# A change to a kernel

A Trainium2 kernel in raw Bass. Each change is traced through the code before it is run; then its result is given, and at the end why.

## The inputs

From the reference program:

~~~python
kernel_name = 'mk_flamingo_gated_d4_seqx_r8_b0d937'
~~~

The reference program's inputs, by name, type and shape:

~~~text
x: float32 [4, 256, 256]
ctx_1024: float32 [4, 256, 128]
g_xattn: float32 [4]
g_ffn: float32 [4]
L0_xattn_in_proj_w: float32 [256, 128]
L0_xattn_conv_w: float32 [256, 4]
L0_xattn_conv_b: float32 [256]
L0_xattn_x_proj_w: float32 [40, 256]
L0_xattn_dt_proj_w: float32 [256, 8]
L0_xattn_dt_proj_b: float32 [256]
L0_xattn_A_log: float32 [256, 16]
L0_xattn_D: float32 [256]
L0_ffn_w_gate: float32 [1024, 256]
L0_ffn_w_up: float32 [1024, 256]
L0_ffn_w_down: float32 [256, 1024]
L1_xattn_Wq: float32 [256, 2048]
L1_xattn_Wk: float32 [128, 2048]
L1_xattn_Wv: float32 [128, 2048]
L1_xattn_Wo: float32 [2048, 256]
L1_xattn_gq: float32 [128]
L1_xattn_gk: float32 [128]
L1_ffn_gate_w: float32 [16, 256]
L1_ffn_expert_gate_up: float32 [16, 352, 256]
L1_ffn_expert_down: float32 [16, 256, 176]
L1_ffn_shared_gate_up: float32 [1408, 256]
L1_ffn_shared_down: float32 [256, 704]
L1_ffn_shared_gate_vec: float32 [1, 256]
L2_xattn_Wq: float32 [128, 128]
L2_xattn_bq: float32 [128]
L2_xattn_Wk: float32 [128, 128]
L2_xattn_bk: float32 [128]
L2_ffn_W1: float32 [1024, 256]
L2_ffn_W2: float32 [256, 1024]
L2_ffn_W3: float32 [1024, 256]
L3_xattn_Wq: float32 [128, 128]
L3_xattn_bq: float32 [128]
L3_xattn_Wk: float32 [128, 128]
L3_xattn_bk: float32 [128]
L3_ffn_gate_weight: float32 [8, 256]
L3_ffn_gate_up_weights: float32 [8, 352, 256]
L3_ffn_down_weights: float32 [8, 256, 176]
L3_ffn_shared_gate_up: float32 [704, 256]
L3_ffn_shared_down: float32 [256, 352]
~~~

## The kernel

This version passes the check below. Parts that the changes do not touch are left out, as marked.

~~~python
def flamingo_kernel(nc, dram, out):
    import concourse.bass as bass
    from concourse import mybir
    from contextlib import ExitStack
    f32, bf16, f32r = mybir.dt.float32, mybir.dt.bfloat16, mybir.dt.float32r
    ALU, ACT = mybir.AluOpType, mybir.ActivationFunctionType
    AX = mybir.AxisListType.X
    P = 128
    DM, TOK, HALF = 256, 1024, 512
    NT, TH = TOK // P, HALF // P
    KC = DM // P
    NS = 16
    HEADS = 16
    HEADS2 = 2 * HEADS
    I0, I2 = 1024, 1024
    E1, F1, TOP1 = 16, 176, 4
    E3, F3, TOP3 = 8, 176, 2
    I1, I3 = 20 * F1, 10 * F3
    NJ = {1: -(-I1 // P), 2: I2 // P, 3: -(-I3 // P)}
    GU, WJ = 2 * KC * P, 2 * KC * P + DM
    J1A = 22
    MAGIC = 1.5 * 2.0 ** 23
    EPS = 1e-5
    SCALE = float(P) ** -0.5
    at = {"fixed": -(-nc.sbuf_base // 64) * 64}
    limit = nc.sbuf_usable_end
    def place(region, name, shape, dt=f32):
        size = 2 if dt == bf16 else 4
        for n in shape[1:]:
            size *= n
        size = -(-size // 64) * 64
        t = nc.alloc_sbuf_tensor_at(name, shape, dt, offset=at[region])
        at[region] += size
        assert at[region] <= limit, (name, at[region], limit)
        return t
# ... lines 36 to 46 left out
    ident = place("fixed", "ident_f", [P, P])
# ... lines 48 to 70 left out
    wvo = place("A1", "a1_wvo", [P, HEADS, DM])
# ... lines 72 to 74 left out
    aw = [place(f"AW{l}", f"am_w{n}{l}", [P, P]) for l in (2, 3) for n in "qk"]
    at["B"] = max(at["A1"], at["A2"])
    at["B0"] = at["B1"] = at["B3"] = at["B"]
    sel = {1: place("B1", "sel1", [96, NJ[1], P], bf16)}
    fr = {1: place("B1", "f1_router", [P, KC, 32])}
    f1a = place("B1", "f1_wa", [P, J1A, WJ])
    at["B1a"] = at["B1"]
    f1b = place("B1", "f1_wb", [P, NJ[1] - J1A, WJ])
    f3w = place("B3", "f3_w", [P, NJ[3], WJ])
    sel[3] = place("B3", "sel3", [96, NJ[3], P], bf16)
    fr[3] = place("B3", "f3_router", [P, KC, 32])
    w0raw = place("B0", "w0_raw", [P, 3, KC * I0])
    at["Bp"] = at["Bm"] = at["Bf"] = at["B0"]
    xpad0 = place("Bm", "m_xpad0", [P, 2, 2, DM + 3])
    u = [place("Bm", f"m_u{h}", [P, 2, HALF]) for h in range(2)]
    dlt = [place("Bm", f"m_delta{h}", [P, 2, HALF]) for h in range(2)]
    du0 = place("Bm", "m_du0", [P, 2, HALF])
    dA = [place("Bm", f"m_dA{i}", [P, 2, HALF]) for i in range(2)]
    dBu = [place("Bm", f"m_dBu{i}", [P, 2, HALF]) for i in range(2)]
    Bs = [place("Bm", f"m_Bs{i}", [P, HALF]) for i in range(3)]
    hst0 = place("Bm", "m_h", [P, 2, HALF])
    hC = [place("Bm", f"m_hC{i}", [P, 2, HALF]) for i in range(2)]
    bcs = [place("Bm", f"m_bc_split{h}", [96, HALF], bf16) for h in range(2)]
    zinv = place("Bm", "m_inv1", [P, 2, HALF])
    hst = [hst0, zinv]
    dts = zinv[0:8, 0, :]
    m_in = place("Bm", "m_in_w", [P, DM])
    m_bc = place("Bm", "m_bc_w", [P, 2, 96])
    m_dt = place("Bm", "m_dt_w", [P, 2, 8])
    m_dtw = place("Bm", "m_dtw", [8, DM])
    xq = [place("Bf", f"q_x{h}", [P, TH, DM], bf16) for h in range(2)]
    xqa = place("Bf", "q_xa", [P, TH, DM])
    xqT = [place("Bf", f"q_xT{h}", [P, KC, HALF], bf16) for h in range(2)]
    sg0 = [place("Bf", f"q_sg{i}", [P, I0]) for i in range(2)]
    h0 = [place("Bf", f"q_h{i}", [P, I0]) for i in range(2)]
    h0a = [place("Bf", f"q_ha{i}", [P, I0]) for i in range(2)]
    hq = place("Bf", "q_hq", [P, I0], bf16)
# ... lines 112 to 117 left out
    sel_bc = place("W0", "sel_bc", [96, 2 * NS, P], bf16)
# ... lines 119 to 122 left out
    PT = place("W1", "a_PT", [P, 2, HALF])
# ... lines 124 to 134 left out
    AQ = KC * P + P
# ... lines 136 to 158 left out
    SOFTPLUS = [(dA[0][:, :, :], dBu[0][:, :, :], hC[0][:, :, :], dA[1][:, :, :]),
                (hst0[:, :, :], dBu[1][:, :, :], hC[1][:, :, :], zinv[:, :, :])]
    BC_PARTS = [[Bs[h][0:96, 256 * p:256 * (p + 1)].bitcast(bf16) for p in range(2)] for h in range(2)]
    c_gate, c_cw, c_cb, c_dtb, c_al, c_D, c_gq, c_gk, c_b = 0, 8, 16, 18, 20, 52, 54, 55, 56
    stack = ExitStack()
    ps = stack.enter_context(nc.psum_tensor("psum", [P, 8, 512], f32))
    psb = ps[:, :, :].bitcast(bf16)
    sems = {}
    def S(name):
        if name not in sems:
            sems[name] = stack.enter_context(nc.semaphore(name))
        return sems[name]
    LOADS = [
# ... lines 172 to 185 left out
    ORDER = ["M", "F0", "A1", "F"]
    POOL_STEPS = [k for k, s in enumerate(ORDER) if s in ("M", "A1")]
    def begin(eng, k):
        if k:
            eng.wait_ge(S("pe_step"), k)
            eng.wait_ge(S("act_step"), k)
            eng.wait_ge(S("dve_step"), k)
            done = sum(1 for s in POOL_STEPS if s < k)
            if done:
                eng.wait_ge(S("pool_step"), done)
    def loaded(eng, *names):
        for n in names:
            group, count = load_count[n]
            eng.wait_ge(S("ld_" + group), count)
    def chain(eng, sem):
        n = [0]
        def link(ins):
            n[0] += 1
            ins.then_inc(S(sem), 1)
            eng.wait_ge(S(sem), n[0])
        return link
    def bc(ap, shape):
        return ap.to_broadcast(shape)
    gate_col = {"M": 0, "F0": 4, "A1": 1, "F1": 5, "A2": 2, "F2": 6, "A3": 3, "F3": 7}
# ... lines 210 to 215 left out
    FT = [(l, h, 2 * (l - 1) + h, j) for l in (1, 2, 3) for h in range(2) for j in range(NJ[l])]
    FN = len(FT)
    FIRST = [G0[l] + h * NJ[l] for l in (1, 2, 3) for h in range(2)] + [FN]
    ROUTED = [2 * NJ[1] if 2 * NJ[1] <= g < G0[3] else g if g < 2 * NJ[1] else g - 2 * NJ[2] for g in range(FN + 1)]
    beside = {}
    def put(place_, *what):
        beside.setdefault(place_, []).append(what)
    def put_norm(p, l, h, d=1):
        put(p, "stats", (f"F{l}", h))
        put(p + d, "normalise", (f"F{l}", h))
        put(p + 2 * d + 1, "xT", l, h, 0)
        put(p + 3 * d + 1, "xT", l, h, 1)
        if l != 2:
            put(p + 4 * d + 1, "logits", l, h)
            put(p + 5 * d + 1, "route", l, h)
            put(p + 7 * d + 1, "cmbT", l, h)
    def put_attention(p, l, h, d=1):
        put(p - 1, "residual", l - 1, h)
        put(p, "stats", (f"A{l}", h))
        put(p + 2 * d, "normalise", (f"A{l}", h))
        put(p + 3 * d, "aT", l, h, 0)
        put(p + 4 * d, "aT", l, h, 1)
        put(p + 5 * d, "apply", l, h, 0)
        put(p + 6 * d, "apply", l, h, 1)
        put_norm(p + 6 * d, l, h, d)
    def put_map(p, l):
        for s_ in range(14):
            put(p, "map", l, s_)
            if 2 <= s_ % 7 < 6:
                put(p + 1, "map_norm", l, s_)
                p += 2
            p += 2
# ... lines 248 to 252 left out
    for s_ in range(4):
        put(2 * FIRST[1] - 3 + 2 * s_, "mix", 2 * s_)
    put(2 * FIRST[1] + 6, "butterfly", 2)
    put(2 * FIRST[1] + 10, "butterfly", 4)
    put_attention(2 * FIRST[1] + 3, 2, 0, 4)
    put_map(2 * FIRST[1] + 12, 3)
    put_attention(2 * FIRST[2] + 3, 2, 1)
    put_attention(2 * FIRST[3] + 3, 3, 0)
    put(2 * FIRST[3] + 2, "router_w", 3)
    put_attention(2 * FIRST[4] + 3, 3, 1, 2)
    put(2 * FIRST[5] + 3, "residual", 3, 0)
    bank7 = [w for p in sorted(beside) for w in beside[p] if w[0] in ("xT", "logits", "cmbT", "map", "mix", "aT", "apply")]
    VALUE_AT = [2 * v for v in range(HEADS // 2)] + [NS + 6 + v for v in range(HEADS // 2)]
    def raw_w(l, j):
        if l == 1:
            return f1a[:, j, :] if j < J1A else f1b[:, j - J1A, :]
        return (f2w if l == 2 else f3w)[:, j, :]
    block = stack.enter_context(nc.Block())
    @block.sync
    def _(sp):
        reached = 0
        for name, dst, step, group in LOADS:
            if step > reached:
                if step == 4:
                    sp.wait_ge(S("f_wg"), G0[2])
                    sp.wait_ge(S("f_wd"), G0[2])
                    sp.wait_ge(S("f_cw"), G0[2])
                elif step == 0.5:
                    sp.wait_ge(S("wvo_copied"), HEADS // 2)
                else:
                    begin(sp, step)
# ... lines 284 to 291 left out
    def _(pe):
        mm = nc.tensor.matmul
        def transpose_norm(h, s, banks=(2, 3)):
            pe.wait_ge(S("ln_done"), ln_index[s])
            for c in range(KC):
                for t in range(TH):
                    last = nc.tensor.transpose(ps[:, banks[c], t * P:(t + 1) * P], xn[h][:, t, c * P:(c + 1) * P], ident[:, :])
            last.then_inc(S("xT_psum"), 1)
        def mm3(out, wh, wl, xh, xl, start, stop, **kw):
            mm(out, wh, xh, start=start, stop=False, **kw)
            mm(out, wh, xl, start=False, stop=False, **kw)
            return mm(out, wl, xh, start=False, stop=stop, **kw)
        def ssm(k):
# ... lines 305 to 324 left out
            def broadcast_B(g):
                if g:
                    pe.wait_ge(S("m_Bcopy"), g)
                mm(ps[:, 2, :], sel_bc[:, g % NS, :], bcs[g // NS][:, :], start=True, stop=True).then_inc(S("m_B"), 1)
            def output(h):
                pe.wait_ge(S("m_yz"), h + 1)
                for t in range(TH):
                    b, lb = t // 2, t % 2
                    for e in range(2):
                        last = nc.tensor.transpose(ps[:, 4 + t // 2, (t % 2) * DM + e * P:(t % 2) * DM + (e + 1) * P],
                                                   u[h][:, e, b * DM + lb * P:b * DM + (lb + 1) * P], ident[:, :])
                return last
            loaded(pe, "wvT0", "wo0")
            broadcast_B(0)
            broadcast_B(1)
            broadcast_B(2)
            for g in range(2 * NS + 1):
                if g:
                    pe.wait_ge(S("m_hC"), g)
                if g < 2 * NS:
                    mm(ps[:, 3, :], sel_bc[:, NS + g % NS, :], bcs[g // NS][:, :], start=True, stop=True).then_inc(S("m_C"), 1)
                if g + 3 < 2 * NS:
                    broadcast_B(g + 3)
                if g:
                    if g == NS + 1:
                        pe.wait_ge(S("m_y_read"), 1)
                    for e in range(2):
                        last = mm(ps[:, e, :], ident[:, :], hC[(g - 1) % 2][:, e, :], start=(g - 1) % NS == 0, stop=(g - 1) % NS == NS - 1)
                    last.then_inc(S("m_y"), 1)
                if g in VALUE_AT:
                    v = VALUE_AT.index(g)
                    if v == HEADS // 2:
                        loaded(pe, "wvT1", "wo1")
                        pe.wait_ge(S("m_res"), 1)
                    if v >= 2:
                        pe.wait_ge(S("wvo_copied"), v - 1)
                    if v == 3:
                        pe.wait_ge(S("w_scales"), 1)
                    mm(ps[:, 4 + v % 2, 0:DM], wvT[:, v % (HEADS // 2), :], wo[:, v % (HEADS // 2), :], start=True, stop=True).then_inc(S("wvo_psum"), 1)
                if g == 5:
                    pe.wait_ge(S("wvo_copied"), 2)
                    pe.wait_ge(S("wabs_part"), 1)
                    pe.wait_ge(S("ones_set"), 1)
                    mm(ps[:, 5, 256:259], ones[:, :], wabs[:, 0:3], start=True, stop=True).then_inc(S("wabs_sum"), 1)
                if g == NS + 2:
                    pe.wait_ge(S("wvo_copied"), HEADS // 2)
                    output(0).then_inc(S("m_out"), 1)
            pe.wait_ge(S("wvo_copied"), HEADS)
            output(1).then_inc(S("pe_step"), 1)
        def ffn0(k):
            def inputs(h):
                pe.wait_ge(S("q_xq"), h + 1)
                for c in range(KC):
                    for t in range(TH):
                        last = nc.tensor.transpose(psb[:, 2, c * HALF + t * P:c * HALF + (t + 1) * P],
                                                   xq[h][:, t, c * P:(c + 1) * P], identb[:, :])
                last.then_inc(S("q_xTp"), 1)
            def gate_up(t):
# ... lines 383 to 385 left out
                for n in range(2):
                    for w, b0, free in ((0, 3, "q_sg"), (1, 5, "q_h")):
# ... lines 388 to 391 left out
                        for c in range(KC):
                            last = mm(ps[:, b0 + n, :], xqT[h][:, c, (t % TH) * P:(t % TH + 1) * P],
                                      w0q[w][:, c * I0 + n * 512:c * I0 + (n + 1) * 512], start=c == 0, stop=c == KC - 1)
                        last.then_inc(S("q_gate" if w == 0 else "q_up"), 1)
            def down(t):
                pe.wait_ge(S("q_hT"), t + 1)
                if t >= 2:
                    pe.wait_ge(S("q_out"), t - 1)
                if t == 0:
                    pe.wait_ge(S("w0_ready"), 3)
                for j in range(I0 // P):
                    last = mm(ps[:, t % 2, 0:DM], hqT[:, j, :], w0q[2][:, j * DM:(j + 1) * DM], start=j == 0, stop=j == I0 // P - 1)
                last.then_inc(S("q_down"), 1)
            def hidden_T(t):
                pe.wait_ge(S("q_hq"), t + 1)
                if t:
                    pe.wait_ge(S("q_hT"), t)
                for j in range(I0 // P):
                    last = nc.tensor.transpose(psb[:, 7, j * P:(j + 1) * P], hq[:, j * P:(j + 1) * P], identb[:, :])
                last.then_inc(S("q_hTp"), 1)
# ... lines 412 to 448 left out
            def norm_transpose(i):
                pe.wait_ge(S("a_qsq"), i + 1)
                pe.wait_ge(S("a_ql"), i + 1)
                for t in range(TH):
                    last = mm(ps[:, 6, t:t + 1], qsq[:, t * P:(t + 1) * P], ones[:, 0:1], start=True, stop=True)
                last.then_inc(S("a_qn"), 1)
                pe.wait_ge(S("a_ktok"), i + 1)
                for t in range(TH):
                    last = nc.tensor.transpose(ps[:, 7, t * P:(t + 1) * P], ktok[:, t * P:(t + 1) * P], ident[:, :])
                last.then_inc(S("a_kt"), 1)
# ... lines 459 to 513 left out
        def use_bank7(w):
            n = bank7.index(w)
            if n:
                pe.wait_ge(S("b7_free"), n)
# ... lines 518 to 575 left out
        def ffns(k):
# ... lines 577 to 593 left out
            def combine(g):
                l, h, q, j = FT[g]
                if l == 2:
                    return
                if j == 0:
                    pe.wait_ge(S("b7_free"), bank7.index(("cmbT", l, h)) + 1)
                    loaded(pe, f"sel{l}")
                if ROUTED[g]:
                    pe.wait_ge(S("f_h"), ROUTED[g])
                mm(ps[:, 6, :], sel[l][:, j, :], cmbT[h][:, :], start=True, stop=True).then_inc(S("f_cw"), 1)
            def down(g):
                l, h, q, j = FT[g]
                if j == 0 and q:
                    pe.wait_ge(S("x_added"), q)
                pe.wait_ge(S("f_wd"), g + 1)
                pe.wait_ge(S("f_hl"), g + 1)
                for t in range(TH):
                    sl = slice(t * P, (t + 1) * P)
                    last = mm3(ps[:, t // 2, (t % 2) * DM:(t % 2 + 1) * DM], hh[g % 2][:, sl], hl[g % 2][:, sl],
                               wdh[g % 3][:, :], wdl[g % 3][:, :], j == 0 and t % 2 == 0, j == NJ[l] - 1, skip_group_check=True)
                last.then_inc(S("f_down"), 1)
# ... lines 615 to 637 left out
    def _(act):
        A = nc.scalar.activation
        link = chain(act, "act_chain")
        def copy(out_, in_):
            return A(out_, in_, ACT.Copy)
        def parts(i):
            if i >= 2:
                act.wait_ge(S("a_q"), i - 1)
                act.wait_ge(S("a_w"), i - 1)
            copy(awh[i % 2][:, 0:KC * P].rearrange("p (c n) -> p c n", c=KC), wq[:, :, (i % HEADS) * P:(i % HEADS + 1) * P])
            copy(awh[i % 2][:, KC * P:AQ], wk[:, (i % HEADS) * P:(i % HEADS + 1) * P]).then_inc(S("a_wh"), 1)
        def norm_T(n, banks, dst):
            act.wait_ge(S("xT_psum"), n)
            for c in range(KC):
                last = copy(dst[:, c, :], ps[:, banks[c], :])
            last.then_inc(S("xT_hi"), 1)
        def ssm(k):
# ... lines 655 to 669 left out
            def sum_weights(i):
                loaded(act, "w0raw")
                return A(w_values[:, :], w0raw[:, i, :], ACT.Abs, accum_out=wabs[:, i:i + 1])
            for h in range(2):
                act.wait_ge(S("m_dbl"), h + 1)
                if h:
                    act.wait_ge(S("m_dpre"), h)
                copy(dts[:, :], ps[0:8, 3 + 4 * h, :]).then_inc(S("m_dts"), 1)
                copy(BC_PARTS[h][0], ps[0:96, 2 + 4 * h, :]).then_inc(S("m_p1"), 1)
                if h:
                    for i in range(2):
# ... lines 681 to 694 left out
                y, w, lnw, inv = SOFTPLUS[h]
                act.wait_ge(S("m_w"), h + 1)
                A(lnw, w, ACT.Ln).then_inc(S("m_ln"), 1)
            for h in range(2):
                y, w, lnw, inv = SOFTPLUS[h]
                act.wait_ge(S("m_ln"), h + 1)
                A(inv, lnw, ACT.Exp, scale=-1.0).then_inc(S("m_lnw"), 1)
            def copy_B(g):
                act.wait_ge(S("m_B"), g + 1)
                if g >= 3:
                    act.wait_ge(S("m_dBu"), g - 2)
                copy(Bs[g % 3][:, :], ps[:, 2, :]).then_inc(S("m_Bcopy"), 1)
            act.wait_ge(S("m_bcs"), 2)
            copy_B(0)
            copy_B(1)
            link(sum_weights(1))
            sum_weights(2).then_inc(S("wabs_part"), 1)
            for g in range(2 * NS):
                h, n = g // NS, g % NS
                if n == 0:
                    act.wait_ge(S("m_du"), h + 1)
                for e in range(2):
                    if g:
                        act.wait_ge(S("m_h"), 2 * (g - 1) + e + 1)
                    A(ps[:, 6 + e, :].rearrange("p (b l) -> p b l", b=2)[:, :, 1:DM],
                      dlt[h][:, e, :].rearrange("p (b l) -> p b l", b=2)[:, :, 1:DM],
                      ACT.Exp, scale=negA[:, e, n:n + 1]).then_inc(S("m_dA"), 1)
                    if e == 0 and g + 2 < 2 * NS:
                        copy_B(g + 2)
                if g - 2 in VALUE_AT:
                    v = VALUE_AT.index(g - 2)
                    act.wait_ge(S("wvo_psum"), v + 1)
                    copy(wvo[:, v, :], ps[:, 4 + v % 2, 0:DM]).then_inc(S("wvo_copied"), 1)
            act.wait_ge(S("w_scales"), 1)
            for i in range(3):
                link(A(w0raw[:, i, :], w0raw[:, i, :], ACT.Identity, scale=winv[:, i:i + 1], bias=magic[:, :]))
                A(w0raw[:, i, :], w0raw[:, i, :], ACT.Identity, bias=nmagic[:, :]).then_inc(S("w0_round"), 1)
            copy(scratch[:, 0:8], tg[:, :]).then_inc(S("act_step"), 1)
        def ffn0(k):
            def inputs(h):
                act.wait_ge(S("q_xTp"), h + 1)
                copy(xqT[h][:, :, :].rearrange("p c t -> p (c t)"), psb[:, 2, :]).then_inc(S("q_xT"), 1)
            inputs(0)
            for t in range(NT + 2):
                if t < NT:
                    if t % TH == 0:
# ... lines 741 to 749 left out
                if t == NT - 2:
                    copy(ch[:, :], ctxT[:, :]).then_inc(S("a_ch"), 1)
                    loaded(act, "wq", "wk")
                    parts(0)
# ... lines 754 to 761 left out
                if t >= 2:
                    act.wait_ge(S("q_hTp"), t - 1)
                    if t >= 3:
                        act.wait_ge(S("q_down"), t - 2)
                    copy(hqT[:, :, :].rearrange("p j t -> p (j t)"), psb[:, 7, :]).then_inc(S("q_hT"), 1)
            copy(scratch[:, 0:8], tg[:, :]).then_inc(S("act_step"), 1)
        def attn1(k):
            def value_parts(i):
                if i >= 2:
                    act.wait_ge(S("a_out"), i - 1)
                copy(voh[i % 2][:, :], wvo[:, i % HEADS, :]).then_inc(S("a_voh"), 1)
            def squares(i):
                act.wait_ge(S("a_k"), i + 1)
                if i:
                    act.wait_ge(S("a_qn"), i)
                A(ksq[:, :], ps[:, 7, :], ACT.Square).then_inc(S("a_ksq"), 1)
                act.wait_ge(S("a_q"), i + 1)
                act.wait_ge(S("a_rks"), i + 1)
                A(qsq[:, :], ps[:, 6, :], ACT.Square).then_inc(S("a_qsq"), 1)
                if i > 1:
                    act.wait_ge(S("a_s"), i - 1)
                copy(qh[i % 2][:, :], ps[:, 6, :]).then_inc(S("a_qh"), 1)
            def keys_hi(i):
                act.wait_ge(S("a_kt"), i + 1)
                act.wait_ge(S("gqk_ready"), 1)
                A(kh[:, :], ps[:, 7, :], ACT.Copy, scale=gqk[:, :]).then_inc(S("a_kh"), 1)
            def ac_hi(i):
                act.wait_ge(S("a_ac"), i + 1)
                if i:
                    act.wait_ge(S("a_out"), i)
                copy(ah[:, :], ps[:, 4, :]).then_inc(S("a_ah"), 1)
            norm_T(1, (6, 7), xTh)
            squares(0)
            keys_hi(0)
            for i in range(HEADS2 + 1):
# ... lines 797 to 806 left out
                if i:
                    act.wait_ge(S("a_pt"), i)
                    if i > 1:
                        act.wait_ge(S("a_ac"), i - 1)
                    copy(PT[:, :, :], ps[:, 4:6, :]).then_inc(S("a_pts"), 1)
                if i + 1 < HEADS2:
                    keys_hi(i + 1)
# ... lines 814 to 824 left out
            ac_hi(HEADS2 - 1)
            copy(scratch[:, 0:8], tg[:, :]).then_inc(S("act_step"), 1)
        def bank7_put(w):
            act.wait_ge(S("b7_put"), bank7.index(w) + 1)
        def side(place_):
            for w in beside.get(place_, ()):
                kind = w[0]
                if kind == "xT":
                    _, l, h, c = w
                    bank7_put(w)
                    copy(xTp[h][0][:, c, :], ps[:, 7, :]).then_inc(S("f_xT_hi"), 1)
                elif kind == "aT":
                    bank7_put(w)
                    copy(xnT[:, w[3], :], ps[:, 7, :]).then_inc(S("b7_free"), 1)
                elif kind == "route":
                    _, l, h = w
# ... lines 841 to 859 left out
            def gu_hi(g):
                l, h, q, j = FT[g]
                if j == 0:
                    loaded(act, {1: "f1a", 2: "f2w", 3: "f3w"}[l])
                if l == 1 and j == J1A:
                    loaded(act, "f1b")
                if g >= 2:
                    act.wait_ge(S("f_gu"), g - 1)
                copy(wgh[g % 2][:, :], raw_w(l, j)[:, 0:GU]).then_inc(S("f_wgh"), 1)
            def d_hi(g):
                l, h, q, j = FT[g]
                if l == 2 and j == 0:
                    act.wait_ge(S("w2_mixed"), 2)
                if g >= 3:
                    act.wait_ge(S("f_down"), g - 2)
                copy(wdh[g % 3][:, :], raw_w(l, j)[:, GU:WJ]).then_inc(S("f_wdh"), 1)
            def rows_hi(g):
                if FT[g][0] == 2:
                    act.wait_ge(S("f_m"), g + 1)
                else:
                    act.wait_ge(S("f_h"), ROUTED[g] + 1)
                if g >= 2:
                    act.wait_ge(S("f_down"), g - 1)
                copy(hh[g % 2][:, :], sg[g % 2][:, :]).then_inc(S("f_hh"), 1)
# ... lines 884 to 917 left out
    def _(dve):
        V = nc.vector
        link = chain(dve, "dve_chain")
        n_tail = [0]
        def stats(h):
            n_tail[0] += 1
            for t in range(TH):
                last = V.bn_stats(bst[:, t, :], x[:, h * TH + t, :])
            link(last)
            for t in range(TH):
                last = V.bn_aggr(mv[:, t, :], bst[:, t, :])
            link(last)
            V.tensor_scalar(ve[:, :], mv[:, :, 1], EPS, None, ALU.add).then_inc(S("ln_var"), 1)
        def normalise(h, dst):
            dve.wait_ge(S("ln_rstd"), n_tail[0])
            for t in range(TH):
                last = V.tensor_scalar(dst[:, t, :], x[:, h * TH + t, :], mv[:, t, 0:1], rstd[:, t:t + 1],
                                       ALU.subtract, ALU.mult)
            last.then_inc(S("ln_done"), 1)
        def tail(h):
            stats(h)
            normalise(h, xn[h])
        def residual(s, h, bank=0):
            xv = x[:, h * TH:(h + 1) * TH, :].rearrange("p t d -> p (t d)")
            c = gate_col[s]
            link(V.scalar_tensor_tensor(xv, ps[:, bank:bank + 2, :].rearrange("p a n -> p (a n)"), tg[:, c:c + 1], xv, ALU.mult, ALU.add))
        def x_lo(n, banks, hi, lo):
            dve.wait_ge(S("xT_hi"), n)
            for c in range(KC):
                last = V.tensor_tensor(lo[:, c, :], ps[:, banks[c], :], hi[:, c, :].bitcast(f32), ALU.subtract)
            last.then_inc(S("xT_ready"), 1)
        def quantise_weights():
            dve.wait_ge(S("wabs_sum"), 1)
            link(V.tensor_scalar(wscale[:, :], ps[:, 5, 256:259], 1.0 / (DM * I0), EPS, ALU.mult, ALU.add))
            V.reciprocal(winv[:, :], wscale[:, :]).then_inc(S("w_scales"), 1)
            dve.wait_ge(S("w_scales"), 1)
        def quantise(i):
            dve.wait_ge(S("w0_round"), i + 1)
            V.tensor_scalar(w0q[i][:, :], w0raw[:, i, :], 1.0, -1.0, ALU.min, ALU.max).then_inc(S("w0_ready"), 1)
            dve.wait_ge(S("w0_ready"), i + 1)
        def ssm(k):
# ... lines 959 to 968 left out
            for h in range(2):
                dve.wait_ge(S("m_xcopy"), h + 1)
                other = (dA[0], dA[1])[h]
                for e in range(2):
                    for c in range(4):
# ... lines 974 to 981 left out
                        else:
                            V.scalar_tensor_tensor(dst, src, w, prev, ALU.mult, ALU.add).then_inc(S("m_conv"), 1)
            loaded(dve, "x")
            tail(0)
            for h in range(2):
# ... lines 987 to 993 left out
                V.tensor_copy(bcs[h][32:64, :], p2[32:64, :])
                V.tensor_copy(bcs[h][64:96, :], r2[64:96, :]).then_inc(S("m_bcs"), 1)
                dve.wait_ge(S("m_bcs"), h + 1)
                if h == 0:
                    tail(1)
            for h in range(2):
                y, w, lnw, inv = SOFTPLUS[h]
                dve.wait_ge(S("m_ex"), h + 1)
                V.tensor_scalar(w, y, 1.0, None, ALU.add).then_inc(S("m_w"), 1)
                dve.wait_ge(S("m_w"), h + 1)
                link(V.scalar_tensor_tensor(du[h][:, :, :], w, 1.0, y, ALU.subtract, ALU.subtract))
# ... lines 1005 to 1008 left out
            def delta(h):
                y, w, lnw, inv = SOFTPLUS[h]
                dve.wait_ge(S("m_lnw"), h + 1)
                link(V.tensor_tensor(du[h][:, :, :], du[h][:, :, :], inv, ALU.mult))
                link(V.tensor_tensor(dlt[h][:, :, :], dlt[h][:, :, :], du[h][:, :, :], ALU.subtract))
                if h == 0:
                    for e in range(2):
                        V.memset(ps[:, 6 + e, :].rearrange("p (b l) -> p b l", b=2)[:, :, 0:1], 0.0)
                V.tensor_tensor(du[h][:, :, :], dlt[h][:, :, :], u[h][:, :, :], ALU.mult).then_inc(S("m_du"), 1)
            delta(0)
            delta(1)
            def gated(h):
                dve.wait_ge(S("m_y"), (h + 1) * NS)
                for e in range(2):
                    last = V.scalar_tensor_tensor(dlt[h][:, e, :], u[h][:, e, :], small[:, c_D + e:c_D + e + 1], ps[:, e, :], ALU.mult, ALU.add)
                last.then_inc(S("m_y_read"), 1)
                dve.wait_ge(S("m_y_read"), h + 1)
                dve.wait_ge(S("m_z"), h + 1)
                for e in range(2):
                    last = V.tensor_tensor(u[h][:, e, :].rearrange("p (b l) -> p b l", b=2), dlt[h][:, e, :].rearrange("p (b l) -> p b l", b=2),
                                           xn[h][:, :, :].rearrange("p (b e) l -> p e b l", e=2)[:, e], ALU.mult)
                last.then_inc(S("m_yz"), 1)
            for g in range(2 * NS + 1):
                if g < 2 * NS:
                    dve.wait_ge(S("m_dBu"), g + 1)
                    if g >= 2:
                        dve.wait_ge(S("m_hC"), g - 1)
                    for e in range(2):
                        dve.wait_ge(S("m_dA"), 2 * g + e + 1)
                        V.tensor_tensor_scan(hst[g % 2][:, e, :], ps[:, 6 + e, :], dBu[g % 2][:, e, :], 0.0, ALU.mult, ALU.add).then_inc(S("m_h"), 1)
                if g:
                    dve.wait_ge(S("m_h"), 2 * g)
                    dve.wait_ge(S("m_C"), g)
                    if g >= 3:
                        dve.wait_ge(S("m_y"), g - 2)
                    V.tensor_tensor(hC[(g - 1) % 2][:, :, :], hst[(g - 1) % 2][:, :, :], bc(ps[:, 3, :].unsqueeze(1), [P, 2, HALF]),
                                    ALU.mult).then_inc(S("m_hC"), 1)
                if g == 6:
                    quantise_weights()
                if g == NS + 1:
                    gated(0)
                if g == NS + 4:
                    dve.wait_ge(S("m_out"), 1)
                    residual("M", 0, 4)
                    V.tensor_copy(scratch[:, 12:13], epsc[:, :]).then_inc(S("m_res"), 1)
                if g == NS + 5:
                    stats(0)
                if g == NS + 8:
                    normalise(0, xn[0])
            gated(1)
            quantise(0)
            dve.wait_ge(S("pe_step"), k + 1)
            residual("M", 1, 4)
            V.tensor_copy(scratch[:, 8:9], epsc[:, :]).then_inc(S("dve_step"), 1)
        def ffn0(k):
            def quantise_x(h):
                q = qs[h]
                am_, s_, r_, su = q[:, 4:8], q[:, 8:12], q[:, 12:16], q[:, 16:20]
                link(V.tensor_reduce(am_, xn[h][:, :, :], AX, ALU.max, apply_absolute_value=True))
                link(V.tensor_scalar(s_, am_, 1.0 / 127.0, EPS, ALU.mult, ALU.add))
# ... lines 1069 to 1077 left out
            def output(t):
                dve.wait_ge(S("q_down"), t + 1)
                V.scalar_tensor_tensor(x[:, t, :], ps[:, t % 2, 0:DM], qs[t // TH][:, 20 + t % TH:21 + t % TH], x[:, t, :],
                                       ALU.mult, ALU.add).then_inc(S("q_out"), 1)
            def within_8_bits(t):
                dve.wait_ge(S("q_r"), t + 1)
                if t:
                    dve.wait_ge(S("q_hTp"), t)
                V.tensor_scalar(hq[:, :], h0a[t % 2][:, :], 127.0, -128.0, ALU.min, ALU.max).then_inc(S("q_hq"), 1)
# ... lines 1087 to 1125 left out
        def attn1(k):
            x_lo(1, (6, 7), xTh, xTl)
            stats(1)
            def key_norms(i):
                dve.wait_ge(S("a_ksq"), i + 1)
                if i:
                    dve.wait_ge(S("a_rk"), i)
                V.tensor_reduce(rks[:, :], ksq[:, :].rearrange("p (t d) -> p t d", t=TH), AX, ALU.add).then_inc(S("a_rks"), 1)
            def queries_lo(i):
                dve.wait_ge(S("a_qh"), i + 1)
                V.tensor_tensor(ql[i % 2][:, :], ps[:, 6, :], qh[i % 2][:, :].bitcast(f32), ALU.subtract).then_inc(S("a_ql"), 1)
            def keys_scaled(i):
                dve.wait_ge(S("a_rk"), i + 1)
                if i:
                    dve.wait_ge(S("a_kt"), i)
                V.tensor_tensor(ktok[:, :].rearrange("p (t d) -> p t d", t=TH), ps[:, 7, :].rearrange("p (t d) -> p t d", t=TH),
                                bc(rk[:, :].unsqueeze(2), [P, TH, P]), ALU.mult).then_inc(S("a_ktok"), 1)
            def query_norms(i):
                dve.wait_ge(S("a_qn"), i + 1)
                if i:
                    dve.wait_ge(S("a_rq"), i)
                V.tensor_copy(rqs[:, :], ps[:, 6, 0:TH]).then_inc(S("a_rqs"), 1)
            def keys_lo(i):
                dve.wait_ge(S("a_kh"), i + 1)
                V.scalar_tensor_tensor(kl[:, :], ps[:, 7, :], gqk[:, :], kh[:, :].bitcast(f32), ALU.mult, ALU.subtract).then_inc(S("a_kT"), 1)
            def ac_lo(i):
                dve.wait_ge(S("a_ah"), i + 1)
                V.tensor_tensor(al[:, :], ps[:, 4, :], ah[:, :].bitcast(f32), ALU.subtract).then_inc(S("a_al"), 1)
# ... lines 1154 to 1195 left out
        def take_logits(l, h):
            e = E1 if l == 1 else E3
            nl = e + 1 if l == 1 else e
            V.tensor_copy(rl[:, :, 0:nl], ps[:, 7, 0:TH * 32].rearrange("p (t n) -> p t n", t=TH)[:, :, 0:nl]).then_inc(S("b7_free"), 1)
            dve.wait_ge(S("b7_free"), bank7.index(("logits", l, h)) + 1)
            V.memset(rp[:, :, e:24], -1.0)
            link(V.tensor_reduce(rc[:, 0, :], rl[:, :, 0:e], AX, ALU.max))
            V.tensor_tensor(rw[:, :, 0:e], rl[:, :, 0:e], bc(rc[:, 0, :].unsqueeze(2), [P, TH, e]), ALU.subtract).then_inc(S("f_shift"), 1)
# ... lines 1204 to 1231 left out
        def bank7_put(w):
            dve.wait_ge(S("b7_put"), bank7.index(w) + 1)
# ... lines 1234 to 1309 left out
            def weighted(g):
                dve.wait_ge(S("f_m"), g + 1)
                dve.wait_ge(S("f_cw"), ROUTED[g] + 1)
                V.tensor_tensor(sg[g % 2][:, :], sg[g % 2][:, :], ps[:, 6, :], ALU.mult).then_inc(S("f_h"), 1)
# ... lines 1314 to 1347 left out
    def _(pool):
        G = nc.gpsimd
        n_rstd = [0]
        def rstd_of():
            n_rstd[0] += 1
            pool.wait_ge(S("ln_var"), n_rstd[0])
            G.tensor_tensor(rstd[:, :], ve[:, :], mhalf[:, :], ALU.pow).then_inc(S("ln_rstd"), 1)
        def parts(i):
            pool.wait_ge(S("a_wh"), i + 1)
            G.tensor_tensor(awl[i % 2][:, 0:KC * P].rearrange("p (c n) -> p c n", c=KC), wq[:, :, (i % HEADS) * P:(i % HEADS + 1) * P],
                            awh[i % 2][:, 0:KC * P].bitcast(f32).rearrange("p (c n) -> p c n", c=KC), ALU.subtract)
            G.tensor_tensor(awl[i % 2][:, KC * P:AQ], wk[:, (i % HEADS) * P:(i % HEADS + 1) * P], awh[i % 2][:, KC * P:AQ].bitcast(f32),
                            ALU.subtract).then_inc(S("a_w"), 1)
        def context_lo():
            pool.wait_ge(S("a_ch"), 1)
            G.tensor_tensor(cl[:, :], ctxT[:, :], ch[:, :].bitcast(f32), ALU.subtract).then_inc(S("a_ctx"), 1)
        def value_parts(i):
            pool.wait_ge(S("a_voh"), i + 1)
            G.tensor_tensor(vol[i % 2][:, :], wvo[:, i % HEADS, :], voh[i % 2][:, :].bitcast(f32), ALU.subtract).then_inc(S("a_vol"), 1)
        def norms(i):
            pool.wait_ge(S("a_rks"), i + 1)
            if i:
                pool.wait_ge(S("a_ktok"), i)
            G.tensor_scalar(rk[:, :], rks[:, :], 1.0 / P, EPS, ALU.mult, ALU.add).then_inc(S("a_rk_var"), 1)
            pool.wait_ge(S("a_rk_var"), i + 1)
            G.tensor_tensor(rk[:, :], rk[:, :], mhalf[:, :], ALU.pow).then_inc(S("a_rk"), 1)
        def norm_q(i):
            pool.wait_ge(S("a_rqs"), i + 1)
            if i > 1:
                pool.wait_ge(S("a_exp"), i - 1)
            G.tensor_scalar(rq[i % 2][:, :], rqs[:, :], 1.0 / P, EPS, ALU.mult, ALU.add).then_inc(S("a_rq_var"), 1)
            pool.wait_ge(S("a_rq_var"), i + 1)
            G.tensor_tensor(rq[i % 2][:, :], rq[i % 2][:, :], mhalf[:, :], ALU.pow).then_inc(S("a_rq"), 1)
        def gu_lo(g):
            l, h, q, j = FT[g]
            pool.wait_ge(S("f_wgh"), g + 1)
            G.tensor_tensor(wgl[g % 2][:, :], raw_w(l, j)[:, 0:GU], wgh[g % 2][:, :].bitcast(f32), ALU.subtract).then_inc(S("f_wg"), 1)
        def d_lo(g):
            l, h, q, j = FT[g]
            pool.wait_ge(S("f_wdh"), g + 1)
            G.tensor_tensor(wdl[g % 3][:, :], raw_w(l, j)[:, GU:WJ], wdh[g % 3][:, :].bitcast(f32), ALU.subtract).then_inc(S("f_wd"), 1)
        def router_lo(l):
            pool.wait_ge(S("r_wh"), 1 if l == 1 else 2)
            G.tensor_tensor(wrl[:, :, :], fr[l][:, :, :], wrh[:, :, :].bitcast(f32), ALU.subtract).then_inc(S("r_w"), 1)
        def side(place_):
            for w in beside.get(place_, ()):
                if w[0] == "stats":
                    rstd_of()
                elif w[0] == "router_w":
                    router_lo(3)
        pool.wait_ge(S("mhalf_set"), 1)
        rstd_of()
        rstd_of()
        for k, s in enumerate(ORDER):
# ... lines 1402 to 1408 left out
            if s == "A1":
# ... lines 1410 to 1413 left out
                for i in range(HEADS2 + 1):
# ... lines 1415 to 1422 left out
                    if i < HEADS2:
                        pool.wait_ge(S("a_ri"), i + 1)
                        G.tensor_tensor(Pm[i % 2][:, :, :], Pm[i % 2][:, :, :], bc(ri[:, :].unsqueeze(2), [P, TH, DM]), ALU.mult).then_inc(S("a_pn"), 1)
                    if i == HEADS + 2:
                        rstd_of()
                pool.wait_ge(S("a_pn"), HEADS2)
                G.tensor_copy(scratch[:, 16:17], mhalf[:, 0:1]).then_inc(S("pool_step"), 1)
                continue
# ... lines 1431 to 1434 left out
                gu_lo(1)
                d_lo(0)
                for g in range(FN):
                    side(2 * g)
                    if g + 2 < FN:
                        gu_lo(g + 2)
                    if g + 1 < FN:
                        d_lo(g + 1)
                    side(2 * g + 1)
                continue
            if s == "M":
                begin(pool, k)
                for g in range(2 * NS):
                    pool.wait_ge(S("m_Bcopy"), g + 1)
                    pool.wait_ge(S("m_du"), g // NS + 1)
                    if g >= 2:
                        pool.wait_ge(S("m_h"), 2 * (g - 1))
                    G.tensor_tensor(dBu[g % 2][:, :, :], du[g // NS][:, :, :], bc(Bs[g % 3][:, :].unsqueeze(1), [P, 2, HALF]),
                                    ALU.mult).then_inc(S("m_dBu"), 1)
                    if g == NS + 7:
                        rstd_of()
                pool.wait_ge(S("m_dBu"), 2 * NS)
                G.tensor_copy(scratch[:, 16:17], mhalf[:, 0:1]).then_inc(S("pool_step"), 1)
    stack.close()
def kernel(**inputs):
    import numpy as np
    import ml_dtypes
    import concourse.bacc as bacc
    from concourse import mybir
    from concourse.bass_utils import run_bass_kernel_spmd
    f = {k: np.asarray(v) for k, v in inputs.items()}
    P = 128
    def rows(w):
        return w.reshape(-1, P, w.shape[1]).transpose(1, 0, 2)
    def pad_rows(w):
        n = -(-w.shape[0] // P) * P
        return np.concatenate([w, np.zeros((n - w.shape[0], w.shape[1]), w.dtype)])
# ... lines 1472 to 1483 left out
    def selector(owner, width, parts, rows_=96):
        s = np.zeros((rows_, width), np.float32)
        for p in parts:
            s[p + owner, np.arange(width)] = 1.0
        return s.astype(ml_dtypes.bfloat16)
    def experts(e, fdim, shared_width):
        n = e * fdim + shared_width
        owner = np.minimum(np.arange(n) // fdim, e)
        full = -(-n // P) * P
        s = np.zeros((96, full), ml_dtypes.bfloat16)
        s[:, :n] = selector(owner, n, (0, 32, 64))
        return s.reshape(96, -1, P)
# ... lines 1496 to 1501 left out
    def tiles(gate, up, down):
        n = -(-gate.shape[0] // P)
        g, u_, d = (pad_rows(w) for w in (gate, up, down))
        gu = [w.reshape(n, P, 2, P).transpose(3, 0, 2, 1).reshape(P, n, 256) for w in (g, u_)]
        return np.concatenate(gu + [d.reshape(n, P, 256).transpose(1, 0, 2)], 2)
    def experts_and_shared(gu, shared_gu, down, shared_down):
        w, ws = gu.shape[1] // 2, shared_gu.shape[0] // 2
        gate, up = (np.concatenate([gu[:, p * w:(p + 1) * w].reshape(-1, 256), shared_gu[p * ws:(p + 1) * ws]]) for p in (0, 1))
        return tiles(gate, up, np.concatenate([down.transpose(0, 2, 1).reshape(-1, 256), shared_down.T]))
    def router(w):
        return rows(np.concatenate([w, np.zeros((32 - w.shape[0], 256), w.dtype)]).T)
# ... lines 1513 to 1535 left out
    for name, a in arrays.items():
        a = np.ascontiguousarray(a)
        given["in_" + name] = a
        t = nc.dram_tensor("in_" + name, a.shape, mybir.dt.from_np(a.dtype), kind="ExternalInput").ap()
        dram[name] = t
    out = nc.dram_tensor("out_x", (P, 8, 256), mybir.dt.float32, kind="ExternalOutput").ap()
# ... lines 1542 to 1545 left out
~~~

## The check

Each version is built for the chip and then run in the instruction-level simulator with its race detector on. The run must end, and the outputs must be finite and agree with the reference within bounds. A version can fail by a data race, a semaphore race, a deadlock, NaN or inf, wrong values, a read of memory that it has not written, or a refusal by the build. The simulator fills memory that was never written with NaN and refuses most reads of bytes that still belong to an earlier tile.

## Change 1, to the kernel above

~~~diff
--- before.py
+++ after.py
@@ -84,7 +84,8 @@
     sel[3] = place("B3", "sel3", [96, NJ[3], P], bf16)
     fr[3] = place("B3", "f3_router", [P, KC, 32])
     w0raw = place("B0", "w0_raw", [P, 3, KC * I0])
-    at["Bp"] = at["Bm"] = at["Bf"] = at["B0"]
+    at["Bp"] = at["Bm"] = at["Bf"] = at["Bc"] = at["B0"]
+    Cs = place("Bc", "m_Cs", [P, HALF])
     xpad0 = place("Bm", "m_xpad0", [P, 2, 2, DM + 3])
     u = [place("Bm", f"m_u{h}", [P, 2, HALF]) for h in range(2)]
     dlt = [place("Bm", f"m_delta{h}", [P, 2, HALF]) for h in range(2)]
@@ -96,7 +97,8 @@
     hC = [place("Bm", f"m_hC{i}", [P, 2, HALF]) for i in range(2)]
     bcs = [place("Bm", f"m_bc_split{h}", [96, HALF], bf16) for h in range(2)]
     zinv = place("Bm", "m_inv1", [P, 2, HALF])
-    hst = [hst0, zinv]
+    hst = [hst0, zinv, dA[0]]
+    hC.append(dA[1])
     dts = zinv[0:8, 0, :]
     m_in = place("Bm", "m_in_w", [P, DM])
     m_bc = place("Bm", "m_bc_w", [P, 2, 96])
@@ -262,7 +264,10 @@
     put_attention(2 * FIRST[4] + 3, 3, 1, 2)
     put(2 * FIRST[5] + 3, "residual", 3, 0)
     bank7 = [w for p in sorted(beside) for w in beside[p] if w[0] in ("xT", "logits", "cmbT", "map", "mix", "aT", "apply")]
-    VALUE_AT = [2 * v for v in range(HEADS // 2)] + [NS + 6 + v for v in range(HEADS // 2)]
+    POOL_HC = [g for g in range(2 * NS) if g % 2 == 0]
+    def pool_hc(g):
+        return sum(1 for r in POOL_HC if r < g)
+    VALUE_AT = [2 * v for v in range(HEADS // 2)] + [NS + 7 + v for v in range(HEADS // 2)]
     def raw_w(l, j):
         if l == 1:
             return f1a[:, j, :] if j < J1A else f1b[:, j - J1A, :]
@@ -338,18 +343,23 @@
             broadcast_B(0)
             broadcast_B(1)
             broadcast_B(2)
-            for g in range(2 * NS + 1):
-                if g:
-                    pe.wait_ge(S("m_hC"), g)
-                if g < 2 * NS:
-                    mm(ps[:, 3, :], sel_bc[:, NS + g % NS, :], bcs[g // NS][:, :], start=True, stop=True).then_inc(S("m_C"), 1)
+            for g in range(2 * NS + 2):
                 if g + 3 < 2 * NS:
                     broadcast_B(g + 3)
-                if g:
-                    if g == NS + 1:
+                if g < 2 * NS:
+                    if g:
+                        pe.wait_ge(S("m_hC"), g)
+                    if pool_hc(g):
+                        pe.wait_ge(S("m_Ccopy"), pool_hc(g))
+                    mm(ps[:, 3, :], sel_bc[:, NS + g % NS, :], bcs[g // NS][:, :], start=True, stop=True).then_inc(S("m_C"), 1)
+                if g >= 2:
+                    if g == NS + 2:
                         pe.wait_ge(S("m_y_read"), 1)
+                    pe.wait_ge(S("m_hC"), g - 1)
+                    if pool_hc(g - 1):
+                        pe.wait_ge(S("m_hCp"), pool_hc(g - 1))
                     for e in range(2):
-                        last = mm(ps[:, e, :], ident[:, :], hC[(g - 1) % 2][:, e, :], start=(g - 1) % NS == 0, stop=(g - 1) % NS == NS - 1)
+                        last = mm(ps[:, e, :], ident[:, :], hC[(g - 2) % 3][:, e, :], start=(g - 2) % NS == 0, stop=(g - 2) % NS == NS - 1)
                     last.then_inc(S("m_y"), 1)
                 if g in VALUE_AT:
                     v = VALUE_AT.index(g)
@@ -366,7 +376,7 @@
                     pe.wait_ge(S("wabs_part"), 1)
                     pe.wait_ge(S("ones_set"), 1)
                     mm(ps[:, 5, 256:259], ones[:, :], wabs[:, 0:3], start=True, stop=True).then_inc(S("wabs_sum"), 1)
-                if g == NS + 2:
+                if g == NS + 3:
                     pe.wait_ge(S("wvo_copied"), HEADS // 2)
                     output(0).then_inc(S("m_out"), 1)
             pe.wait_ge(S("wvo_copied"), HEADS)
@@ -704,6 +714,11 @@
                 if g >= 3:
                     act.wait_ge(S("m_dBu"), g - 2)
                 copy(Bs[g % 3][:, :], ps[:, 2, :]).then_inc(S("m_Bcopy"), 1)
+            def copy_C(g):
+                act.wait_ge(S("m_hC"), g + 1)
+                if pool_hc(g):
+                    act.wait_ge(S("m_hCp"), pool_hc(g))
+                copy(Cs[:, :], ps[:, 3, :]).then_inc(S("m_Ccopy"), 1)
             act.wait_ge(S("m_bcs"), 2)
             copy_B(0)
             copy_B(1)
@@ -721,10 +736,15 @@
                       ACT.Exp, scale=negA[:, e, n:n + 1]).then_inc(S("m_dA"), 1)
                     if e == 0 and g + 2 < 2 * NS:
                         copy_B(g + 2)
+                if g - 2 in POOL_HC:
+                    copy_C(g - 2)
                 if g - 2 in VALUE_AT:
                     v = VALUE_AT.index(g - 2)
                     act.wait_ge(S("wvo_psum"), v + 1)
                     copy(wvo[:, v, :], ps[:, 4 + v % 2, 0:DM]).then_inc(S("wvo_copied"), 1)
+            copy_C(2 * NS - 2)
+            act.wait_ge(S("wvo_psum"), HEADS)
+            copy(wvo[:, HEADS - 1, :], ps[:, 4 + (HEADS - 1) % 2, 0:DM]).then_inc(S("wvo_copied"), 1)
             act.wait_ge(S("w_scales"), 1)
             for i in range(3):
                 link(A(w0raw[:, i, :], w0raw[:, i, :], ACT.Identity, scale=winv[:, i:i + 1], bias=magic[:, :]))
@@ -1031,29 +1051,33 @@
             for g in range(2 * NS + 1):
                 if g < 2 * NS:
                     dve.wait_ge(S("m_dBu"), g + 1)
-                    if g >= 2:
-                        dve.wait_ge(S("m_hC"), g - 1)
+                    if g >= 3:
+                        dve.wait_ge(S("m_hC"), g - 2)
+                        dve.wait_ge(S("m_hCp"), pool_hc(g - 2))
                     for e in range(2):
                         dve.wait_ge(S("m_dA"), 2 * g + e + 1)
-                        V.tensor_tensor_scan(hst[g % 2][:, e, :], ps[:, 6 + e, :], dBu[g % 2][:, e, :], 0.0, ALU.mult, ALU.add).then_inc(S("m_h"), 1)
+                        V.tensor_tensor_scan(hst[g % 3][:, e, :], ps[:, 6 + e, :], dBu[g % 2][:, e, :], 0.0, ALU.mult, ALU.add).then_inc(S("m_h"), 1)
                 if g:
                     dve.wait_ge(S("m_h"), 2 * g)
                     dve.wait_ge(S("m_C"), g)
-                    if g >= 3:
-                        dve.wait_ge(S("m_y"), g - 2)
-                    V.tensor_tensor(hC[(g - 1) % 2][:, :, :], hst[(g - 1) % 2][:, :, :], bc(ps[:, 3, :].unsqueeze(1), [P, 2, HALF]),
-                                    ALU.mult).then_inc(S("m_hC"), 1)
+                    if g >= 4:
+                        dve.wait_ge(S("m_y"), g - 3)
+                    if g - 1 in POOL_HC:
+                        V.tensor_tensor(hC[(g - 1) % 3][:, 0, :], hst[(g - 1) % 3][:, 0, :], ps[:, 3, :], ALU.mult).then_inc(S("m_hC"), 1)
+                    else:
+                        V.tensor_tensor(hC[(g - 1) % 3][:, :, :], hst[(g - 1) % 3][:, :, :], bc(ps[:, 3, :].unsqueeze(1), [P, 2, HALF]),
+                                        ALU.mult).then_inc(S("m_hC"), 1)
                 if g == 6:
                     quantise_weights()
-                if g == NS + 1:
+                if g == NS + 2:
                     gated(0)
-                if g == NS + 4:
+                if g == NS + 5:
                     dve.wait_ge(S("m_out"), 1)
                     residual("M", 0, 4)
                     V.tensor_copy(scratch[:, 12:13], epsc[:, :]).then_inc(S("m_res"), 1)
-                if g == NS + 5:
+                if g == NS + 6:
                     stats(0)
-                if g == NS + 8:
+                if g == NS + 9:
                     normalise(0, xn[0])
             gated(1)
             quantise(0)
@@ -1444,6 +1468,11 @@
                 continue
             if s == "M":
                 begin(pool, k)
+                def hc_half(g):
+                    pool.wait_ge(S("m_Ccopy"), pool_hc(g) + 1)
+                    if g >= 3:
+                        pool.wait_ge(S("m_y"), g - 2)
+                    G.tensor_tensor(hC[g % 3][:, 1, :], hst[g % 3][:, 1, :], Cs[:, :], ALU.mult).then_inc(S("m_hCp"), 1)
                 for g in range(2 * NS):
                     pool.wait_ge(S("m_Bcopy"), g + 1)
                     pool.wait_ge(S("m_du"), g // NS + 1)
@@ -1451,8 +1480,11 @@
                         pool.wait_ge(S("m_h"), 2 * (g - 1))
                     G.tensor_tensor(dBu[g % 2][:, :, :], du[g // NS][:, :, :], bc(Bs[g % 3][:, :].unsqueeze(1), [P, 2, HALF]),
                                     ALU.mult).then_inc(S("m_dBu"), 1)
-                    if g == NS + 7:
+                    if g - 3 in POOL_HC:
+                        hc_half(g - 3)
+                    if g == NS + 8:
                         rstd_of()
+                hc_half(2 * NS - 2)
                 pool.wait_ge(S("m_dBu"), 2 * NS)
                 G.tensor_copy(scratch[:, 16:17], mhalf[:, 0:1]).then_inc(S("pool_step"), 1)
     stack.close()
~~~

### Trace

1. Hunks in order.
- Placement: new region `Bc` starts at `at["B0"]`; `Cs` is [P, 512] f32, 2048 bytes, on the same start as `xpad0`.
- `hst` gains `dA[0]` as slot 2; `hC` gains `dA[1]` as slot 2.
- `POOL_HC` is the even steps, `pool_hc(g)` counts even r < g; the second half of `VALUE_AT` becomes 23..30.
- PE: loop 0..33; `broadcast_B` moves ahead of the `m_hC` wait; C waits also on `m_Ccopy`; y lags two steps, reads `hC[(g - 2) % 3]`, waits on `m_hCp`; `output(0)` moves to 19.
- ACT: `copy_C` from bank 3 to `Cs`; tail `copy_C(30)` and the last `wvo` copy.
- DVE: three slots, half products on even steps, `gated`, `residual`, `stats` and `normalise` one step later.
- Pool: `hc_half` three trips behind, `rstd_of` at 24, tail `hc_half(30)`.

2. Storage of `Cs`. `xpad0` has 2*2*259*4 = 4144 bytes, so `Cs` sits inside it. Does anyone still need `xpad0`? The conv products on DVE precede `tail(0)`, both softplus passes and `delta`. `copy_C(0)` waits `m_hC` >= 1, from a DVE instruction behind the whole conv. The conv results have passed through `m_conv` and the later `m_w` and `m_du` steps by then. The definition of `du` (its second half) lies in left-out lines; nothing printed puts a live buffer of the scan loop on these bytes. The space total does not grow past `Bm`.

3. New slots. `dA[0]` is y of `SOFTPLUS[0]`, last read when `du[0]` is formed; `dA[1]` is inv of half 0, read by the linked multiply in `delta(0)`. The exponentials of the loop go to PSUM banks 6 and 7, so neither `dA` is used there. Slot 2 is first written at scan 2, and at hC(2), after both deltas. Pool's first write into `dA[1]` is `hc_half(2)`, behind `m_Ccopy` 2, hence behind `m_hC` 3. Shapes are [P, 2, HALF] in each case.

4. Bank 3 on three engines. The Trainium skill's PSUM page says two engines on one bank and quadrant collide, reads against reads included. Does ACT overlap DVE? Step 0: PE writes C(0), `m_C` = 1; DVE reads half 0, `m_hC` = 1; ACT's `copy_C(0)` waits `m_hC` >= 1, then gives `m_Ccopy` = 1. PE's C(1) waits `m_hC` >= 1 and `pool_hc(1)` = 1 copy. C(2) waits `m_hC` >= 2 with one copy. DVE's next read, hC(1), waits `m_C` >= 2, which follows the copy. At the end C(31) waits `m_hC` 31 and `m_Ccopy` 16, and copy 16 is `copy_C(30)`. The bank is held by one engine at a time.

5. `Cs` reuse. `copy_C(2)` waits `m_hCp` >= 1, so `hc_half(0)` has read. `copy_C(30)` waits 15, halves 0..28. `hc_half(g)` waits `m_Ccopy` >= `pool_hc(g) + 1`: 1, 2, ..., 16. Each count names one copy and each semaphore has one producing engine.

6. `hst` reuse. Scan 3 rewrites slot 0: `m_hC` >= 1 and `m_hCp` >= `pool_hc(1)` = 1 cover both readers of step 0. Scan 4 rewrites slot 1: `m_hC` >= 2, step 1 was DVE alone. Scan 31 needs `m_hC` 29 and `pool_hc(29)` = 15, which includes step 28. Pool's read of `hst` is ordered after the scan, since `m_Ccopy` follows `m_hC`, and DVE waits `m_h` >= 2g before that product.

7. `hC` reuse. DVE at trip 4 writes slot 0 for step 3 and waits `m_y` >= 1, meaning y(0). Pool's `hc_half(4)` waits `m_y` >= 2, y(1), the prior user of slot 1. PE's y(j) at trip j+2 waits `m_hC` >= j+1 and `m_hCp` >= `pool_hc(j+1)`; y(0) needs 1 and 1, y(31) needs 32 and 16. Both halves are present for each read. Half 1 on even steps comes from Pool and on odd steps from DVE.

8. Can the lag deadlock? Trip by trip: C(1) needs `copy_C(0)`, at ACT trip 2 after exp 2 and `copy_B(4)`. Exp 2 needs scan 1; `copy_B(4)` needs `broadcast_B(4)`, issued at PE trip 1 ahead of C(1) because of the moved line. Had it stayed behind the C wait, this would be a cycle. It does not.
   Scan g needs `hc_half(g - 3)`, on Pool trip g after dBu(g). That needs `copy_C(g - 3)` at ACT trip g-1, which needs exp(g-1), hence scan g-2, and hC(g-3). All are earlier than scan g. For g = 17, scan 17 needs `hc_half(14)`, `copy_C(14)` at ACT trip 16 and y(11), from PE trip 13. This closes.

9. Middle joins. `gated(0)` on DVE trip 18 waits `m_y` >= 16, y(15) at PE trip 17, which needs `m_hCp` 8, the half of step 14 on Pool trip 17. PE trip 17's C(17) needs copy 9, `copy_C(16)` at ACT trip 18, which needs scan 17 and `broadcast_B(20)`; the latter is first on PE trip 17. PE trip 18 issues C(18) after hC(17), then waits `m_y_read` before restarting banks 0 and 1. `output(0)` on trip 19 needs `m_yz` 1 and eight `wvo` copies (the eighth at ACT trip 16). `residual` on DVE trip 21 sets `m_res`, awaited by value 8 on PE trip 23. `stats(0)` at 22, `rstd_of` on Pool 24 after dBu(24), `normalise` on DVE 25: no ring.

10. `wvo` copies. Values 8..15 are at PE 23..30. Value 10 at 25 waits `wvo_copied` 9, done at ACT trip 25, which needs scan 24, `broadcast_B(27)` from PE trip 24 and no later PE work. In-loop copies reach trip 31, value 14; value 15 is the explicit tail copy, giving 16 before `output(1)`. At PE 5 and 6 the `wabs` product in bank 5 still follows two copies, and value 3 still waits `w_scales`; DVE trip 6 needs only y(2) and C(5) for that.

11. Tail. ACT's `copy_C(30)` needs hC(30), whose C(30) precedes it; Pool's `hc_half(30)` follows; y(30) and y(31) then close `m_y` = 32 and free `gated(1)`. May `hc_half(30)` still run into F0, where `xq` covers `Cs`? `begin` waits on `dve_step`, and that lies behind `m_y` 32, behind `m_hCp` 16.

12. Legality: Pool's new product takes `hC`, `hst` and `Cs`, all SBUF, since the skill bars it from PSUM. DVE's half product has one PSUM input. ACT reads PSUM and writes SBUF.

13. Weighing: no printed line gives a fault. The riskiest access is `copy_C` writing `Cs` over `xpad0`; the `m_hC` wait behind the conv closes it, with the left-out `du` line as the remaining doubt. Forecast: the version should pass.

Verdict before the run: it passes the check (chance of passing: 80 in 100).

### Result

The version passed the check. It also gave the right result on a Trainium2 chip.

## Why change 1 passed

A near version failed with a data race:

~~~text
PsumBankConflict: PSUM bank conflict (core 0): DVE READ(psum) and the earlier Activation READ(psum) both use PSUM bank 3, partitions 0-31, and nothing orders them: the earlier instruction is Activation instruction #44 and engine DVE is only synchronized with Activation instructions through #43.
Prior Instruction I-6934 : ACT Activation wait:S[m_C]>=2 out=[dt.float32@m_dA1_107_set:[[1024, 128], [1, 512]]] in=[dt.float32@psum_set+1536:[[4096, 128], [1, 512]], 0, 1, 0] func=ActivationFunctionType.Copy  update:S[m_Ccopy]++1
[cut]
~~~

From that version to this one (the hunks that bear on the fault; 5 others are left out):

~~~diff
--- before.py
+++ after.py
@@ -98,5 +99,5 @@
     zinv = place("Bm", "m_inv1", [P, 2, HALF])
     hst = [hst0, zinv, dA[0]]
-    Cs = dA[1][:, 0, :]
+    hC.append(dA[1])
     dts = zinv[0:8, 0, :]
     m_in = place("Bm", "m_in_w", [P, DM])
@@ -264,8 +265,8 @@
     put(2 * FIRST[5] + 3, "residual", 3, 0)
     bank7 = [w for p in sorted(beside) for w in beside[p] if w[0] in ("xT", "logits", "cmbT", "map", "mix", "aT", "apply")]
-    POOL_HC = [g for g in range(2 * NS) if g % 2]
+    POOL_HC = [g for g in range(2 * NS) if g % 2 == 0]
     def pool_hc(g):
         return sum(1 for r in POOL_HC if r < g)
-    VALUE_AT = [2 * v for v in range(HEADS // 2)] + [NS + 6 + v for v in range(HEADS // 2)]
+    VALUE_AT = [2 * v for v in range(HEADS // 2)] + [NS + 7 + v for v in range(HEADS // 2)]
     def raw_w(l, j):
         if l == 1:
@@ -343,20 +344,21 @@
             broadcast_B(1)
             broadcast_B(2)
-            for g in range(2 * NS + 1):
-                if g:
-                    pe.wait_ge(S("m_hC"), g)
+            for g in range(2 * NS + 2):
+                if g + 3 < 2 * NS:
+                    broadcast_B(g + 3)
                 if g < 2 * NS:
+                    if g:
+                        pe.wait_ge(S("m_hC"), g)
                     if pool_hc(g):
                         pe.wait_ge(S("m_Ccopy"), pool_hc(g))
                     mm(ps[:, 3, :], sel_bc[:, NS + g % NS, :], bcs[g // NS][:, :], start=True, stop=True).then_inc(S("m_C"), 1)
-                if g + 3 < 2 * NS:
-                    broadcast_B(g + 3)
-                if g:
-                    if g == NS + 1:
+                if g >= 2:
+                    if g == NS + 2:
                         pe.wait_ge(S("m_y_read"), 1)
-                    if pool_hc(g):
-                        pe.wait_ge(S("m_hCp"), pool_hc(g))
+                    pe.wait_ge(S("m_hC"), g - 1)
+                    if pool_hc(g - 1):
+                        pe.wait_ge(S("m_hCp"), pool_hc(g - 1))
                     for e in range(2):
-                        last = mm(ps[:, e, :], ident[:, :], hC[(g - 1) % 2][:, e, :], start=(g - 1) % NS == 0, stop=(g - 1) % NS == NS - 1)
+                        last = mm(ps[:, e, :], ident[:, :], hC[(g - 2) % 3][:, e, :], start=(g - 2) % NS == 0, stop=(g - 2) % NS == NS - 1)
                     last.then_inc(S("m_y"), 1)
                 if g in VALUE_AT:
@@ -714,8 +716,8 @@
                 copy(Bs[g % 3][:, :], ps[:, 2, :]).then_inc(S("m_Bcopy"), 1)
             def copy_C(g):
-                act.wait_ge(S("m_C"), g + 1)
+                act.wait_ge(S("m_hC"), g + 1)
                 if pool_hc(g):
                     act.wait_ge(S("m_hCp"), pool_hc(g))
-                copy(Cs, ps[:, 3, :]).then_inc(S("m_Ccopy"), 1)
+                copy(Cs[:, :], ps[:, 3, :]).then_inc(S("m_Ccopy"), 1)
             act.wait_ge(S("m_bcs"), 2)
             copy_B(0)
@@ -735,11 +737,13 @@
                     if e == 0 and g + 2 < 2 * NS:
                         copy_B(g + 2)
-                if g - 1 in POOL_HC:
-                    copy_C(g - 1)
+                if g - 2 in POOL_HC:
+                    copy_C(g - 2)
                 if g - 2 in VALUE_AT:
                     v = VALUE_AT.index(g - 2)
                     act.wait_ge(S("wvo_psum"), v + 1)
                     copy(wvo[:, v, :], ps[:, 4 + v % 2, 0:DM]).then_inc(S("wvo_copied"), 1)
-            copy_C(2 * NS - 1)
+            copy_C(2 * NS - 2)
+            act.wait_ge(S("wvo_psum"), HEADS)
+            copy(wvo[:, HEADS - 1, :], ps[:, 4 + (HEADS - 1) % 2, 0:DM]).then_inc(S("wvo_copied"), 1)
             act.wait_ge(S("w_scales"), 1)
             for i in range(3):
@@ -1058,22 +1061,22 @@
                     dve.wait_ge(S("m_h"), 2 * g)
                     dve.wait_ge(S("m_C"), g)
-                    if g >= 3:
-                        dve.wait_ge(S("m_y"), g - 2)
+                    if g >= 4:
+                        dve.wait_ge(S("m_y"), g - 3)
                     if g - 1 in POOL_HC:
-                        V.tensor_tensor(hC[(g - 1) % 2][:, 0, :], hst[(g - 1) % 3][:, 0, :], ps[:, 3, :], ALU.mult).then_inc(S("m_hC"), 1)
+                        V.tensor_tensor(hC[(g - 1) % 3][:, 0, :], hst[(g - 1) % 3][:, 0, :], ps[:, 3, :], ALU.mult).then_inc(S("m_hC"), 1)
                     else:
-                        V.tensor_tensor(hC[(g - 1) % 2][:, :, :], hst[(g - 1) % 3][:, :, :], bc(ps[:, 3, :].unsqueeze(1), [P, 2, HALF]),
+                        V.tensor_tensor(hC[(g - 1) % 3][:, :, :], hst[(g - 1) % 3][:, :, :], bc(ps[:, 3, :].unsqueeze(1), [P, 2, HALF]),
                                         ALU.mult).then_inc(S("m_hC"), 1)
                 if g == 6:
                     quantise_weights()
-                if g == NS + 1:
+                if g == NS + 2:
                     gated(0)
-                if g == NS + 4:
+                if g == NS + 5:
                     dve.wait_ge(S("m_out"), 1)
                     residual("M", 0, 4)
                     V.tensor_copy(scratch[:, 12:13], epsc[:, :]).then_inc(S("m_res"), 1)
-                if g == NS + 5:
+                if g == NS + 6:
                     stats(0)
-                if g == NS + 8:
+                if g == NS + 9:
                     normalise(0, xn[0])
             gated(1)
~~~

The place most likely to break is PSUM bank 3, which three engines now use on even steps: PE writes C, DVE reads it for half 0, ACT reads it for `Cs`. `act.wait_ge(S("m_hC"), g + 1)` in `copy_C` keeps the two reads apart. DVE's product increments `m_hC` on completion, so the copy starts only after it. PE then writes the next C only after `pe.wait_ge(S("m_hC"), g)` and the `m_Ccopy` wait, and DVE's following read waits on `m_C`.

The near version had `act.wait_ge(S("m_C"), g + 1)`. Its message shows the copy with `wait:S[m_C]>=2`, output in `m_dA1` and input at `psum_set+1536`, which is `copy_C(1)` into the old `Cs = dA[1][:, 0, :]`. The same `m_C` value also releases DVE's half product, likely the product of step 1, so two reads of bank 3 had no order between them.

The rule comes from the message and from the Trainium skill's PSUM page: two engines on one bank and quadrant collide, reads against reads included.

Taking C after `m_hC` delays `copy_C` by a trip. The y lag, the third `hC` slot and the early `broadcast_B` fit that delay; dropping those alone is not run.

The trace in hindsight. The forecast was right. Step 4 decided it: it asked whether ACT and DVE could overlap on bank 3 and closed this with the `m_hC` wait, the line among those that differ that removes the reported conflict.

Step 10 is false where it says "DVE trip 6 needs only y(2) and C(5)". Scan 6 comes first on that trip and also needs `m_dBu` 7, `m_dA` 14, `m_hC` 4 and `m_hCp` 2. None of these needs PE work behind value 3 (`broadcast_B(8)` is on PE trip 5), so the conclusion stands.

Step 2 rests partly on left-out lines: the conv and the second half of `du`. The pass settles those doubts for the simulator, and the chip gave the right result.

To carry over. When a second engine is given a read of a PSUM bank that another engine already reads after the same write, check that one of the two reads waits for the other's completion and not only for the producer's semaphore, because two reads collide as well. Then recheck for cycles, since the added order delays the next write of that bank.
